# A change to a kernel

A Trainium2 kernel in raw Bass. Each change is traced through the code before it is run; then its result is given, and at the end why.

## The inputs

The reference program's inputs, by name, type and shape:

~~~text
x: float32 [8, 112, 512]
ctx_2048: float32 [8, 375, 512]
L0_attn_W_K: float32 [16, 128, 512]
L0_attn_W_Q: float32 [16, 128, 512]
L0_attn_W_V: float32 [16, 128, 512]
L0_attn_W_O: float32 [512, 2048]
L0_xattn_Wq: float32 [512, 512]
L0_xattn_Wk: float32 [512, 512]
L0_xattn_Wv: float32 [512, 512]
L0_ffn_gate_w: float32 [8, 512]
L0_ffn_expert_gate: float32 [8, 352, 512]
L0_ffn_expert_up: float32 [8, 352, 512]
L0_ffn_expert_down: float32 [8, 512, 352]
L0_ffn_shared_gate: float32 [704, 512]
L0_ffn_shared_up: float32 [704, 512]
L0_ffn_shared_down: float32 [512, 704]
~~~

## The kernel

This version passes the check below. Parts that the changes do not touch are left out, as marked.

~~~python
from contextlib import ExitStack
import concourse.bass as bass
from concourse import mybir
F32 = mybir.dt.float32
F32R = mybir.dt.float32r
U32 = mybir.dt.uint32
ALU = mybir.AluOpType
ACT = mybir.ActivationFunctionType
X = mybir.AxisListType.X
NB, T, D, NT = 8, 112, 512, 896
HT = NT // 2
KC = 4
NH, DH = 16, 128
M, MC, MS = 375, 3, 125
XH = 16
VW = 32
NE, NI = 8, 352
NS = 6
BS = 128
NBLK = (2 * NT + NE * (BS - 1)) // BS
NP, NO = 7, 7
NSL = NP + NO
RW = D + 2
# ... lines 24 to 26 left out
NA = 7
# ... lines 28 to 30 left out
LNE = 1e-5
# ... lines 32 to 38 stand in the diff
    def __init__(self, sem, keys, step):
        self.sem, self.keys, self.step, self.fired = sem, list(keys), step, 0
# ... lines 41 to 43 left out
    def did(self, key):
        assert self.keys[self.fired] == key, (key, self.keys[self.fired])
        self.fired += 1
        return self.sem, self.step
# ... lines 48 to 55 left out
class Once:
    def __init__(self, eng):
        self.eng, self.seen = eng, {}
    def wait_ge(self, sem, n):
# ... lines 60 to 66 stand in the diff
        place = [nc.sbuf_base + 63 & ~63]
        top = nc.sbuf_usable_end & ~31
        def over(name, shape, dt, offset):
            n = 4
            for d in shape[1:]:
                n *= d
            assert offset % 32 == 0 and offset + n <= top, (name, offset, n, top)
            return nc.alloc_sbuf_tensor_at(name, shape, dt, offset=offset)
# ... lines 75 to 83 left out
        def sig(name, keys, step=1):
            return Sig(stack.enter_context(nc.semaphore(name)), keys, step)
        def lane(name, keys):
            return sig("d_" + name, keys, 16)
        banks = [stack.enter_context(nc.psum_tensor(f"bank{i}", [128, 512], F32)) for i in range(8)]
        ident = sb("ident", [128, 128], F32)
# ... lines 90 to 97 left out
        zt = over("zt", [128, RW], F32, place[0])
        xn = [sb("xn0", [128, D], F32)]
        w01 = sb("w01", [T, 2, NB], F32)
        slot = sb("slot", [T, 2, NB], U32)
        eid = sb("eid", [1, NSL], U32)
        base = place[0]
        slots_d = nc.dram_tensor("slots", (NBLK * BS, RW), F32).ap()
        xa = sb("xa", [128, NA, D], F32)
        mask = sb("mask", [T, T], F32)
# ... lines 107 to 112 left out
        wqx = [over(f"wqx{i}", [128, KC, D], F32R, place_w + i * KC * D * 4) for i in range(2)]
        wv_f = sb("wv_f", [128, KC, 256], F32)
# ... lines 115 to 117 left out
        ctx_f = [over(f"ctx_f{i}", [128, KC, MS], F32, place_wo + i * 2048) for i in range(2)]
# ... lines 119 to 134 left out
        rs = [sb(f"rs{i}", [T, 4], F32) for i in range(2)]
# ... lines 136 to 143 stand in the diff
            o += 16 * HT
# ... lines 145 to 147 left out
        ctx = [pair(f"ctx{i}", [128, KC, MS]) for i in range(2)]
        start_p = place[0]
        wide = top - 32768
        assert start_p <= wide
        place[0] = wide
        wkv = pair("wkv", [128, KC, 2, D])
        room = {
            "xa": [base, base + NA * D * 4], "mask": [base + NA * D * 4, place_f],
            "wv": [place_w + 2 * KC * D * 4, place_wo], "wo": [place_w2, place_qk], "mid": [place_qk, place_z],
            "z": [place_z, place_z2], "free": [start_p, wide],
# ... lines 158 to 166 left out
        def pairl(name, shape, where):
            return sbl(name + "_hi", shape, F32R, where), sbl(name + "_lo", shape, F32R, where)
        sq = [sbl(f"sq{i}", [MS, 256], F32, "wv") for i in range(2)]
        kn = [sbl(f"kn{i}", [MS, 256], F32, "wv") for i in range(2)]
        vb = [sbl(f"vb{i}", [MS, XH, VW], F32, "wv" if i < 2 else "mid") for i in range(6)]
        assert room["wv"][0] == place_w + 2 * KC * D * 4 + 2 * XH * 64 * 4
        kT = [sbl(f"kT{i}", [128, 2, MS], F32, "mid") for i in range(6)]
        assert room["mid"][0] == place_v
        ctx += [pairl(f"ctx{i}", [128, KC, MS], "mid") for i in (2, 3)]
        assert room["mid"][0] <= place_v + NB * 256 * 4
        ee = [sbl(f"ee{i}", [MS, 4 * T], F32, "mid" if i < 6 else "z") for i in range(8)]
        qT = [sbl(f"qT{i}", [128, 2, 2, T], F32, "mid") for i in range(2)]
        oo = [sbl(f"oo{i}", [128, 4 * T], F32, w) for i, w in enumerate(("mid", "mask"))]
# ... lines 180 to 186 left out
        gw = pairl("gw", [128, KC, NE], "mid")
# ... lines 188 to 214 left out
        rows = [sb("rows0", [T, 4, RW], F32)]
# ... lines 216 to 231 left out
        tab = sb("tab", [T, 2 * T + NE * NE + NSL * NE + NE + NB], F32)
# ... lines 233 to 245 left out
        QK = [(n, j) for n in range(2) for j in range(2)]
        VB = (0, 2, 4, 6)
# ... lines 248 to 261 stand in the diff
        pj_uses = [("v", 0, 0), ("v", 0, 2)] + qk_uses(0) + [("v", 0, 4), ("v", 0, 6)]
# ... lines 263 to 272 left out
        keys = [(u, m) for u in range(NU) for m in range(MC)]
# ... lines 274 to 277 left out
        def aside(n):
            b, i = n // 6, n % 6
            if i in (0, 3):
                return ("o", n // MC - 1) if n else None
# ... lines 282 to 288 stand in the diff
            if n + 3 < NK:
# ... lines 290 to 300 left out
        its, unit_of, job_of, last_of = [], [], [], {}
# ... lines 302 to 320 left out
        for n, (kind, j, k, _) in enumerate(its):
# ... lines 322 to 345 left out
        down_end = {c: [d for d in downs if d[1] == c][-1] for c in range(NS)}
# ... lines 347 to 371 stand in the diff
            while r < T:
# ... lines 373 to 387 left out
        padded = lane("pad", [0])
        consts_set = sig("consts_set", ["eps1", "zt", "zn", "eps"] + [("one", i) for i in range(12)] + [("route", i) for i in range(NE + NRB + 2)])
# ... lines 390 to 392 left out
        scaled1 = sig("scaled1", range(len(FIRST)))
# ... lines 394 to 399 left out
        wv_hi, wv_lo, wv0_lo = sig("wv_hi", range(NH // 2)), sig("wv_lo", range(1, NH // 2)), sig("wv0_lo", [0])
        wo_hi, wo_lo = sig("wo_hi", range(NH // 2)), sig("wo_lo", range(NH // 2))
        pj_full = sig("pj_full", pj_uses)
        pj_dve = sig("pj_dve", [u for u in pj_uses if not by_act(u)])
# ... lines 404 to 409 left out
        pt_dve, pt_act = sig("pt_dve", range(NH)), sig("pt_act", range(NH))
# ... lines 411 to 417 stand in the diff
# ... lines 418 to 434 left out
# ... lines 435 to 447 stand in the diff
# ... lines 448 to 451 left out
        pr, p2, eq, oh, oc, sc = m3("pr"), m3("p2"), m3("eq"), [m3("oh0"), m3("oh1")], m3("oc"), m3("sc")
# ... lines 453 to 458 left out
        cum = small["cum"][:, :].rearrange("p (b e) -> p b e", e=NE)
# ... lines 460 to 467 left out
        def tensor(e):
# ... lines 469 to 483 left out
            def qk_pe(h, n, j):
                u, p = ("qk", h, n, j), wqk[h % 2]
                w.wait_ge(*(wqk_lo if h > 1 else wqk0_lo)[h])
                w.wait_ge(*xT_done[1][3 * n + 3])
                pj_wait(u)
                for k in range(KC):
                    i = mm3(PJ[u][:, 0:HT], at(p, ALL, k, toks(j * 128, 128)), at(xT, ALL, k, toks(n * HT, HT)),
                            k == 0, k == KC - 1)
                i.then_inc(*pj_full.did(u))
# ... lines 493 to 511 left out
            def v_pe(p, groups=VB):
                w.wait_ge(*(wv_lo[p] if p else wv0_lo[0]))
                for b in groups:
# ... lines 515 to 522 stand in the diff
                                    at(wv, ALL, k, ALL), k == 0, k == KC - 1)
                    i.then_inc(*pj_full.did(u))
            def scores_pe(h):
# ... lines 526 to 553 left out
            def z_pe(h):
# ... lines 555 to 557 left out
                for g in range(2):
# ... lines 559 to 561 left out
                    for c in range(4):
                        i = e.matmul(PJ[u][:, c * T:(c + 1) * T], vv[h // 2 % 2][:, 4 * g + c, o:o + 128],
# ... lines 564 to 573 stand in the diff
                    i.then_inc(*pj_full.did(u))
# ... lines 575 to 578 left out
            def turn_first(i):
                w.wait_ge(*(xn_act if i < 5 else xn_dve)[i])
                if i > 3:
                    w.wait_ge(*xT_done[1][i - 4])
                turn_rows(banks[(6, 7, 4, 5)[i % 4]], xn_f[i], 128).then_inc(*turned1.did(i))
# ... lines 584 to 598 stand in the diff
            qk_pe(0, 0, 1)
# ... lines 600 to 603 left out
            for h in range(NH - 1):
                pair_o = 0 < h < 14 and h % 2 == 0
                if h + 1 in SEVEN:
# ... lines 607 to 612 left out
# ... lines 613 to 629 stand in the diff
# ... lines 630 to 667 left out
            def rows_turn(it):
                n, u = at_item[it], ("t", it)
                w.wait_ge(*kn_done[it])
                tx_free(tx_before[u])
                for g in range(2):
                    i = e.transpose(TX[u][:, g * MS:(g + 1) * MS], kn[n % 2][0:MS, g * 128:(g + 1) * 128], ident[0:MS, 0:MS])
                i.then_inc(*tx_full.did(u))
# ... lines 675 to 899 left out
# ... lines 900 to 912 stand in the diff
            o_pe(last, (6,))
# ... lines 914 to 929 left out
# ... lines 930 to 938 stand in the diff
            e.matmul(GU["R"][0:T, 0:64], tab[:, T:2 * T], small["cum"][:, 0:64], start=False, stop=True)
            e.matmul(GU["R"][0:T, 64:72], tab[:, T:2 * T], small["cum"][:, 64:72], start=True, stop=True).then_inc(*gu_full.did("R"))
# ... lines 941 to 949 left out
        def scalar(e):
            w, own = Once(e), chain["act"]
            def hi(out, src):
                return e.activation(out, src, ACT.Copy)
# ... lines 954 to 959 left out
            def norm_root(which, j, R):
                w.wait_ge(*mv_done[which][j])
                w.wait_ge(*consts_set["eps1"])
                root(which, j, R, mv[0:R, j, 1:2], rstd[0:R, j:j + 1], epsc[0:R, 1:2]).then_inc(*root_done[which].did(j))
# ... lines 964 to 983 left out
            def qk_act(h, halves=range(2)):
                if h > 1:
                    w.wait_ge(*scored[h - 2, 1])
                for n in halves:
                    u = ("qk", h, n, 1)
                    w.wait_ge(*pj_full[u])
                    hi(qk[h % 2][:, 1, toks(n * HT, HT)], PJ[u][:, 0:HT]).then_inc(*pj_act.did(u))
# ... lines 991 to 1020 left out
            def pt_copy(h):
                w.wait_ge(*p_turned[h, 1])
                if h:
                    w.wait_ge(*pj_full["z", h - 1, 1])
                hi(pt[1][:, :], banks[7][0:T, 0:4 * T]).then_inc(*pt_act.did(h))
            def z_act(h):
                if h > 1:
                    w.wait_ge(*pj_full["o", h // 2 - 1, NA - 1])
                for g in range(2):
                    u = ("z", h, g)
                    w.wait_ge(*pj_full[u])
# ... lines 1032 to 1047 stand in the diff
                w.wait_ge(*consts_set["eps1"])
                root(1, g, 128, mv[:, a:b, 1], rstd[:, a:b], epsc[:, 1:2]).then_inc(*root_done[1].did(g))
# ... lines 1050 to 1053 left out
            def first_hi(i):
                w.wait_ge(*turned1[i])
                norm_hi(1, i, 128, banks[(6, 7, 4, 5)[i % 4]])
# ... lines 1057 to 1061 left out
            wv_hi_act(0)
# ... lines 1063 to 1073 stand in the diff
                first_hi(i)
# ... lines 1075 to 1084 left out
            for h in range(NH - 1):
# ... lines 1086 to 1110 left out
                elif h == 13:
# ... lines 1112 to 1115 left out
                    pt_copy(h)
# ... lines 1117 to 1130 stand in the diff
                    exp_act(h + 1, (1,))
            def rows_square(u, m):
                n = at_item[u, m]
                R = T if m == "q" else MS
# ... lines 1135 to 1145 left out
            def rows_root(u, m):
                n = at_item[u, m]
                R = T if m == "q" else MS
# ... lines 1149 to 1166 left out
            def norm_hi_x(which, b):
                w.wait_ge(*tx_full["n", which, b])
                norm_hi(which, b, T, TX["n", which, b])
# ... lines 1170 to 1253 left out
            def part_hi(k, p):
                for n, a, b in piece(k):
                    if n == p:
                        w.wait_ge(*(Fd_in if p == 3 else Fu_in)[k % 2][k])
                        if k == 1:
# ... lines 1259 to 1271 stand in the diff
                w.wait_ge(*t_full["x", j])
# ... lines 1273 to 1313 left out
            def wqx_hi_act(k):
                w.wait_ge(*wqx_in[0])
                w.wait_ge(*pj_full["qk", NH - 1, 1, 1])
                hi(wqx[0][:, 2 * k:2 * k + 2, :], wqx_f[:, 2 * k:2 * k + 2, :]).then_inc(*wqx_hi.did(k))
# ... lines 1318 to 1324 stand in the diff
            rows_root(*keys[1])
# ... lines 1326 to 1341 stand in the diff
                step(n)
                if n == 0:
                    w.wait_ge(*gw_in[0])
# ... lines 1345 to 1375 left out
        def vector(e):
            w, own = Once(e), chain["dve"]
            def low(out, src, high):
                return e.tensor_tensor(out, src, high.bitcast(F32), ALU.subtract)
# ... lines 1380 to 1401 left out
            def qk_dve(h, halves=range(2)):
                if h > 1:
                    w.wait_ge(*scored[h - 2, 1])
                for n in halves:
                    u = ("qk", h, n, 0)
                    w.wait_ge(*pj_full[u])
                    e.tensor_copy(qk[h % 2][:, 0, toks(n * HT, HT)], PJ[u][:, 0:HT]).then_inc(*pj_dve.did(u))
# ... lines 1409 to 1478 left out
            def pt_copy(h):
                w.wait_ge(*p_turned[h, 0])
                if h:
                    w.wait_ge(*pj_full["z", h - 1, 1])
                e.tensor_copy(pt[0][:, :], banks[6][0:T, 0:4 * T]).then_inc(*pt_dve.did(h))
            def z_low(h):
                for g in range(2):
                    u, z = ("z", h, g), (ALL, h % 2, toks(g * HT, HT))
                    w.wait_ge(*z_hi[h, g])
                    low(zT[1].__getitem__(z), PJ[u][:, 0:HT], zT[0].__getitem__(z)).then_inc(*pj_dve.did(u))
            def o_add(p, tiles):
                for j in tiles:
                    u = ("o", p, j)
                    w.wait_ge(*pj_full[u])
                    if p:
                        w.wait_ge(*pj_dve["o", p - 1, j])
                    e.tensor_tensor(xa[:, j, :], xa[:, j, :], PJ[u][:, :], ALU.add).then_inc(*pj_dve.did(u))
            def first_stats(i):
                w.wait_ge(*x_in[i][0])
                stats(1, i, 128, xa[:, i, :])
# ... lines 1499 to 1509 left out
            def wqk_low(h):
                w.wait_ge(*wqk_hi[h])
                low(wqk[h][1][:, :, :], wqk_f[h][:, :, :], wqk[h][0][:, :, :]).then_inc(*wqk0_lo.did(h))
# ... lines 1513 to 1536 stand in the diff
            qk_dve(0, (0,))
# ... lines 1538 to 1561 left out
            for h in range(NH - 1):
                pair_o = 0 < h < 14 and h % 2 == 0
                if h + 1 in SEVEN:
                    first_sum(h + 1)
                    if pair_o:
# ... lines 1567 to 1573 stand in the diff
                    o_add(h // 2 - 1, range(3, NA))
# ... lines 1575 to 1588 stand in the diff
# ... lines 1589 to 1595 left out
            def rows_sum(u, m):
                n = at_item[u, m]
                R = T if m == "q" else MS
                w.wait_ge(*squared[(u, m), "sq"])
                e.tensor_reduce(ss[n % 2][0:R, :], sq[n % 2][0:R, :].rearrange("p (h d) -> p h d", d=16), X, ALU.add).then_inc(
                    *summed.did((u, m)))
            def rows_finish(u, m, between=()):
                n = at_item[u, m]
                R = T if m == "q" else MS
# ... lines 1605 to 1623 left out
            def k_copy(u, m):
                n = keys.index((u, m))
                w.wait_ge(*tx_full["t", (u, m)])
                if n > 5:
                    w.wait_ge(*scored_x[n - 6, 3])
                e.tensor_copy(kT[n % 6][:, :, :], TX["t", (u, m)][:, 0:2 * MS].rearrange("p (g t) -> p g t", g=2)).then_inc(
                    *k_copied.did((u, m)))
# ... lines 1631 to 1733 left out
            def part_low(k, p):
                for n, a, b in piece(k):
                    if n == p:
                        w.wait_ge(*e_hi[k, p])
                        low(E[k % 2][1][:, a:b], F[k % 2][:, a:b], E[k % 2][0][:, a:b]).then_inc(*e_lo.did((k, p)))
            def turned_low(j):
                w.wait_ge(*xg_hi[j])
                low(xgT[j % 2][1][:, :, :], TB["x", j][:, :].rearrange("p (k t) -> p k t", k=KC), xgT[j % 2][0][:, :, :]).then_inc(
                    *xg_lo.did(j))
            def ht_low_dve(j):
# ... lines 1744 to 1750 stand in the diff
                    if j > 3:
                        w.wait_ge(*added[j % 4][j - 4])
                    e.tensor_scalar(yg[j % 4][:, :], YB[kind, j][:, :], meta[:, unit_of[j], 1:2], None, ALU.mult).then_inc(
                        *y_done.did((kind, j)))
# ... lines 1755 to 1766 stand in the diff
                    for i in splits(n, 0):
# ... lines 1768 to 1781 left out
                    for i in splits(n, 1):
# ... lines 1783 to 1795 stand in the diff
# ... lines 1796 to 1803 left out
            def wqx_low(k):
                w.wait_ge(*wqx_hi[k])
                z = slice(2 * k, 2 * k + 2)
                low(wqx[1][:, z, :], wqx_f[:, z, :], wqx[0][:, z, :]).then_inc(*wqx_lo.did(k))
# ... lines 1808 to 1819 left out
            z_low(NH - 1)
# ... lines 1821 to 1841 stand in the diff
# ... lines 1842 to 1883 left out
            do(e.tensor_tensor(eq, p2, each(v8("m2")), ALU.is_equal))
# ... lines 1885 to 1892 stand in the diff
                e.tensor_tensor(to[:, n:, :], src[:, n:, :], src[:, 0:NB - n, :], ALU.add).then_inc(*own.step())
                e.tensor_copy(to[:, 0:n, :], src[:, 0:n, :]).then_inc(*own.step())
                w.wait_ge(*own.last())
# ... lines 1896 to 1902 stand in the diff
# ... lines 1903 to 1905 left out
            do(e.tensor_tensor(w01[:, 1, :], v8("m2"), v8("f"), ALU.mult))
# ... lines 1907 to 1914 stand in the diff
# ... lines 1915 to 1985 left out
        def gpsimd(e):
            w, own = Once(e), chain["pool"]
            def low(out, src, high):
                return e.tensor_tensor(out, src, high.bitcast(F32), ALU.subtract)
# ... lines 1990 to 1998 left out
            def ws_low(h):
                w.wait_ge(*ws_hi[h])
# ... lines 2001 to 2014 stand in the diff
            e.iota(zt[:, 0:1].bitcast(mybir.dt.int32), [[0, 1]], base=NT, channel_multiplier=1).then_inc(*consts_set.did("zn"))
            for h in range(NH - 1):
# ... lines 2017 to 2028 left out
                if h == 13:
# ... lines 2030 to 2050 stand in the diff
                if n == 0:
# ... lines 2052 to 2056 left out
            for i in range(NE + NRB):
                e.memset(consts[:, i:i + 1], float(NE - i if i < NE else (i - NE) * BS)).then_inc(*consts_set.did(("route", i)))
# ... lines 2059 to 2067 stand in the diff
                        w.wait_ge(*scattered[0][i][4 * i + 3])
                        e.tensor_copy(rows[i][:, :, 1:2], w01[:, 1, 4 * i:4 * i + 4].unsqueeze(2)).then_inc(*weighed1.did(i))
# ... lines 2070 to 2090 left out
        def sync(e):
# ... lines 2092 to 2104 left out
            def v_move(p, k):
                w.wait_ge(*pj_dve["v", p, 4 * k])
                w.wait_ge(*pj_act["v", p, 4 * k + 2])
                if p > 1:
                    w.wait_ge(*pj_full["z", 2 * p - 3, 1])
# ... lines 2110 to 2128 stand in the diff
            wqk_load(1)
            e.dma_start(mask[:, :], mask_d).then_inc(*mask_in.did(0))
# ... lines 2131 to 2135 left out
            for h in range(1, NH - 1):
# ... lines 2137 to 2166 stand in the diff
                for b in range(NB):
# ... lines 2168 to 2257 left out
def kernel(x, ctx_2048, L0_attn_W_K, L0_attn_W_Q, L0_attn_W_V, L0_attn_W_O, L0_xattn_Wq, L0_xattn_Wk, L0_xattn_Wv,
# ... lines 2259 to 2263 left out
    def c(a):
        return np.ascontiguousarray(a)
# ... lines 2266 to 2274 left out
    ctx = inner(np.asarray(ctx_2048).reshape(NB, MC, MS, D))
    wcat = np.concatenate([np.asarray(L0_xattn_Wk), np.asarray(L0_xattn_Wv)], axis=0)
    wcat = wcat.reshape(2, XH, 16, 2, D).transpose(0, 3, 1, 2, 4).reshape(2 * 512, D)
    wkv = inner(wcat).reshape(128, KC * 1024)
    wqx = inner(L0_xattn_Wq).reshape(128, KC * D)
    gw = inner(L0_ffn_gate_w)
# ... lines 2281 to 2284 left out
    moe = np.zeros((NS, 128, SC), np.float32)
# ... lines 2286 to 2292 left out
    wexp = np.concatenate([eup.reshape(NE, 128, KC * 2 * NI), edn], axis=2)
# ... lines 2294 to 2296 left out
    number = np.arange(T)[:, None] + T * np.arange(NB)[None, :]
    cst = np.concatenate([np.triu(np.ones((T, T)), 1), np.tile(row, (T, 1)), number], axis=1).astype(np.float32)
# ... lines 2299 to 2305 stand in the diff
    nc = bacc.Bacc("TRN2", target_bir_lowering=False, num_devices=1)
# ... lines 2307 to 2311 left out
~~~

## The check

Each version is built for the chip and then run in the instruction-level simulator with its race detector on. The run must end, and the outputs must be finite and agree with the reference within bounds. A version can fail by a data race, a semaphore race, a deadlock, NaN or inf, wrong values, a read of memory that it has not written, or a refusal by the build. The simulator fills memory that was never written with NaN and refuses most reads of bytes that still belong to an earlier tile. The race detector takes semaphore waits and drains, with what follows from them, as order. Queue order serves between TensorE's matmuls and transposes, except in the row-tile case below; on another engine it does not order a compute instruction's write after an earlier compute instruction's read, whatever the distance. It also counts as data races, when nothing orders them, two engines on one PSUM bank and 32-partition quadrant, reads included; two matmuls from different row tiles of one tiling mode into one bank and quadrant; and two Pool instructions in which different Q7 cores both read or both write the same 16 partitions, the cores being counted from each operand's start partition. A wait on an engine's compute instruction covers its earlier compute instructions. Most reads of SBUF or PSUM bytes last written under another tensor's name are refused, padding included.

## Change 1, to the kernel above

~~~diff
--- before.py
+++ after.py
@@ -32,7 +32,7 @@
 SC = KC * 256 + D
 LAST = 2 * D
 NRB = -(-NT // BS)
-FIRST = ((0, 1), (1, 4), (4, NA))
+FIRST = ((0, 1), (1, 3), (3, 4), (4, NA))
 SEVEN = range(2, 14)
 ORDER = (1, 2, 6, 7, 5, 4, 3)
 class Sig:
@@ -60,7 +60,7 @@
         if self.seen.get(id(sem), 0) < n:
             self.seen[id(sem)] = n
             self.eng.wait_ge(sem, n)
-def decoder_layer(nc, x_d, ctx_d, wqk_d, wv_d, wo_d, wqx_d, wkv_d, gw_d, moe_d, wexp_d, ident_d, mask_d, cst_d,
+def decoder_layer(nc, x_d, ctx_d, wqk_d, wv_d, wo_d, wqx_d, wkv_d, gw_d, moe_d, wexp_d, mask_d, cst_d,
                   out_d):
     stack = ExitStack()
     with stack:
@@ -136,8 +136,11 @@
         rc = [sb(f"rc{i}", [T, 4], F32) for i in range(2)]
         end_a = place[0]
         ws = [over(f"ws{n}", [128, KC, 256], F32R, end_a + i * KC * 1024) for i, n in enumerate(("hi", "lo"))]
+        wkv_f3 = over("wkv_f3", [128, KC, 256], F32, end_a)
+        ctx_f23 = [over(f"ctx_f{i}", [128, KC, MS], F32, end_a + KC * 1024 + (i - 2) * 2048) for i in (2, 3)]
         o = end_a + 2 * KC * 1024
         tx, tx_f, part = [], [], []
+        diff = over("diff", [128, 128], mybir.dt.int32, o)
         for i in range(4):
             tx_f.append([over(f"tx_f{i}{n}", [128, 2, HT], F32, o + k * 8 * HT) for k, n in enumerate("ab")])
             tx.append([over(f"tx{i}{n}", [128, 2, HT], F32R, o + k * 8 * HT) for k, n in enumerate(("hi", "lo"))])
@@ -248,14 +251,14 @@
         def qk_uses(h):
             return [("p", h, i) for i in ORDER] if h in SEVEN else [("qk", h, n, j) for n, j in QK]
         def during(h):
-            q = qk_uses(h + 1)
+            q = qk_uses(h + 1)[h == 14:]
             if h % 2:
                 return q + [("v", (h + 1) // 2, b) for b in (4, 6)]
             o = [("o", h // 2 - 1, j) for j in range(NA)] if 0 < h < 14 else []
             return q[:2] + o[:3] + q[2:] + o[3:]
         def behind(h):
             if h == 13:
-                return [("o", 6, j) for j in range(NA)]
+                return qk_uses(NH - 1)[:1] + [("o", 6, j) for j in range(NA)]
             return [("v", h // 2 + 1, b) for b in (0, 2)] if h % 2 == 0 and h < 14 else []
         def by_act(u):
             return (u[0] == "p" and u[2] == 1) or (u[0] == "qk" and u[3] == 1) or (u[0] == "v" and u[2] % 4 == 2)
@@ -282,7 +285,7 @@
             if i == 1:
                 return ("n", 2, b + 1) if b + 1 < NB else None
             return (("n", 3, b - 1) if i == 2 else ("g", b - 1, i + 1)) if b else None
-        tx_uses = [("t", keys[0]), ("t", keys[1]), ("n", 2, 0), ("t", keys[2])]
+        tx_uses = [("t", keys[0]), ("t", keys[1]), ("t", keys[2]), ("n", 2, 0)]
         for n in range(NK):
             if aside(n):
                 tx_uses += [aside(n)]
@@ -347,25 +350,29 @@
         def splits(n, when):
             kind, j, k, second = its[n]
             if kind == "s":
-                return {(0, 2): [(1, 0), (1, 3)], (1, 2): [(2, 0), (2, 3)], (1, 1): [(3, 0)], (2, 0): [(3, 2)], (2, 2): [(3, 1)]}.get((k, when), [])
+                return {(0, 2): [(1, 0), (1, 3)], (1, 2): [(2, 0), (2, 3)], (1, 1): [(3, 0)], (2, 0): [(3, 2)], (2, 2): [(3, 1)], (2, 1): [(4, 2)]}.get((k, when), [])
             if when == 2:
                 return []
             if k == NJ - 1:
                 return [] if when else [(k, 3)] if second else [(k - 1, 3)]
             if second:
-                return ([(k, 3)] if k > 3 else [(4, 2)], [(k + 1, 3)])[when]
+                return ([(k, 3)] if k > 3 else [(4, 1)], [(k + 1, 3)])[when]
             if k == 3:
-                return [(3, 3), (4, 0), (4, 1)] if when else []
+                return [(3, 3)] if when else [(4, 0)]
             return ([(k + 1, 0), (k + 1, 1)], [(k + 1, 2)])[when]
         KP = [(0, p[0]) for p in piece(0)] + [i for n in range(len(its)) for w_ in (0, 2, 1) for i in splits(n, w_)]
         JE = range(NBLK)
         chain = {n: Chain(stack.enter_context(nc.semaphore("own_" + n))) for n in ("act", "dve", "pool")}
         x_in = [lane(f"x{j}", [0]) for j in range(NA)]
-        id_in, mask_in = lane("ident", [0]), lane("mask", [0])
+        mask_in = lane("mask", [0])
+        diff_set, ident_set = sig("diff_set", [0]), sig("ident_set", [0])
         wqk_in = [lane(f"wqk{i}", range(i, NH, 2)) for i in range(2)]
         wv_in, wo_in = lane("wv", range(NH // 2)), lane("wo", range(NH // 2))
-        wkv_in, wqx_in, gw_in, clear = lane("wkv", range(KC)), lane("wqx", [0]), lane("gw", [0]), lane("clear", [0])
-        ctx_in = [lane(f"ctx{i}", range(i, NB * MC, 2)) for i in range(2)]
+        wkv_in, wqx_in, gw_in, clear = lane("wkv", range(KC)), lane("wqx", [0]), lane("gw", [0]), lane("clear", range(3))
+        ctx_lane = [lane(f"ctx{i}", [n for n in range(i, NB * MC, 2) if n not in (2, 3)]) for i in range(2)]
+        ctx23_in = lane("ctx23", (2, 3))
+        ctx_in = [ctx23_in if n in (2, 3) else ctx_lane[n % 2] for n in range(NB * MC)]
+        ctx_from = [ctx_f23[n - 2] if n in (2, 3) else ctx_f[n % 2] for n in range(NB * MC)]
         row_parts = {}
         for b in range(NB):
             r, row_parts[b] = 0, []
@@ -411,7 +418,7 @@
         wkv_hi, wkv_lo = sig("wkv_hi", range(KC)), sig("wkv_lo", range(KC))
         wqx_hi, wqx_lo = sig("wqx_hi", range(2)), sig("wqx_lo", range(2))
         gw_hi, gw_lo = sig("gw_hi", [0]), sig("gw_lo", [0])
-        ctx_hi, ctx_lo = sig("ctx_hi", range(NB * MC)), sig("ctx_lo", range(NB * MC))
+        ctx_hi, ctx_lo = sig("ctx_hi", [2, 3, 0, 1, *range(4, NB * MC)]), sig("ctx_lo", range(NB * MC))
         kb_full, summed, rooted = (sig(n, items) for n in ("kb_full", "summed", "rooted"))
         squared = sig("squared", [(it, p) for it in items for p in ("sq", "v") if it[1] != "q" or p == "sq"])
         kn_done, tx_full, q_turned = sig("kn_done", items), sig("tx_full", tx_uses), sig("q_turned", range(NU))
@@ -435,13 +442,13 @@
         h_hi, h_lo = sig("h_hi", h_order), sig("h_lo", h_order)
         ac_full = sig("ac_full", downs)
         xs_first = sig("xs_first", range(4))
-        probs_in, probs_done, oc_done, cum_done = (sig(n, [0]) for n in ("probs_in", "probs_exp", "oc_done", "cum_done"))
+        probs_in, probs_done, counted = sig("probs_in", [0]), sig("probs_exp", [0]), sig("counted", ["oc", "cum"])
         slot_done, eid_done, rows_n = sig("slot_done", [0]), sig("eid_done", [0]), sig("rows_n", range(NB))
         e_hi = sig("e_hi", KP)
         e_lo = sig("e_lo", KP)
         t_full, xg_hi, xg_lo = sig("t_full", t_uses), sig("xg_hi", JE), sig("xg_lo", JE)
         ht_hi, ht_lo, y_full, y_done = sig("ht_hi", JE), sig("ht_lo", JE), sig("y_full", y_uses), sig("y_done", y_uses)
-        numbered, weighed = sig("numbered", range(2)), sig("weighed", [(0, 0), (0, 1)])
+        labelled = sig("labelled", [(x, i) for i in range(2) for x in ("number", "weight")])
         weighed1 = sig("weighed1", range(2))
         def m3(name):
             return small[name][:, 0:64].rearrange("p (b e) -> p b e", e=NE)
@@ -515,8 +522,8 @@
                     u = ("v", p, b)
                     pj_wait(u)
                     for c in range(min(2, NA - b)):
-                        if p == 0 and b == 0 and c:
-                            turn_first(2)
+                        if p == 0 and b + c in (1, 2):
+                            turn_first(b + c + 1)
                         w.wait_ge(*xT_done[1][b + c])
                         for k in range(KC):
                             i = mm3(PJ[u][:, c * 256:c * 256 + 256], at(xT, ALL, k, toks((b + c) * 128, 128)),
@@ -564,10 +571,10 @@
                                      pt[g][:, c * T:(c + 1) * T], start=True, stop=True)
                     i.then_inc(*pj_full.did(u))
             def o_pe(p, tiles):
-                w.wait_ge(*pj_dve["z", 2 * p + 1, 1])
                 w.wait_ge(*wo_lo[p])
                 for j in tiles:
                     u = ("o", p, j)
+                    w.wait_ge(*pj_dve["z", 2 * p + 1, 0 if (j + 1) * 128 <= HT else 1])
                     pj_wait(u)
                     for c in range(2):
                         i = mm3(PJ[u][:, :], at(zT, ALL, c, toks(j * 128, 128)), at(wo, ALL, c, ALL), c == 0, c == 1)
@@ -584,15 +591,12 @@
             def warm(n):
                 for _ in range(n):
                     e.transpose(banks[3][:, 0:128], ident[:, :], ident[:, :])
-            w.wait_ge(*id_in[0])
-            warm(14)
+            w.wait_ge(*ident_set[0])
+            warm(24)
             turn_first(0)
-            warm(34)
+            warm(24)
             turn_first(1)
-            warm(4)
-            v_pe(0, (0,))
-            turn_first(3)
-            v_pe(0, (2,))
+            v_pe(0, (0, 2))
             qk_pe(0, 0, 0)
             for i in range(4, NA):
                 turn_first(i)
@@ -613,17 +617,15 @@
                     if pair_o:
                         o_pe(h // 2 - 1, range(3, NA))
                 else:
-                    for n, j in QK:
+                    for n, j in QK[h == 14:]:
                         qk_pe(h + 1, n, j)
                 if h % 2:
                     v_pe((h + 1) // 2, (4, 6))
                 turn_p(h)
+                scores_pe(h + 1)
+                z_pe(h)
                 if h == 13:
-                    z_pe(h)
-                scores_pe(h + 1)
-                if h != 13:
-                    z_pe(h)
-                if h == 13:
+                    qk_pe(NH - 1, *QK[0])
                     o_pe(6, range(NA))
                 elif h % 2 == 0 and h < 14:
                     v_pe(h // 2 + 1, (0, 2))
@@ -900,13 +902,14 @@
             rows_pe(*keys[2])
             z_pe(NH - 1)
             rows_turn(keys[0])
+            o_pe(last, (0,))
             rows_pe(*keys[3])
-            o_pe(last, (0,))
             rows_turn(keys[1])
-            o_pe(last, (1, 2))
+            o_pe(last, (1,))
+            rows_turn(keys[2])
+            o_pe(last, (2,))
             norm_turn(2, 0)
             o_pe(last, (3,))
-            rows_turn(keys[2])
             rows_pe(0, "q")
             o_pe(last, (4, 5))
             queries_turn(0)
@@ -930,9 +933,9 @@
             up_pe(0, 3, 0)
             up_pe(0, 3, 1)
             down_pe(2, (0, 3))
-            w.wait_ge(*oc_done[0])
+            w.wait_ge(*counted["oc"])
             w.wait_ge(*tab_in[1])
-            w.wait_ge(*cum_done[0])
+            w.wait_ge(*counted["cum"])
             w.wait_ge(*consts_set["route", NE + NRB])
             gu_wait("R")
             e.matmul(GU["R"][0:T, 0:64], tab[:, 0:T], small["oc"][:, :], start=True, stop=False)
@@ -1032,16 +1035,17 @@
                     hi(zT[0][:, h % 2, toks(g * HT, HT)], PJ[u][:, 0:HT]).then_inc(*z_hi.did((h, g)))
             def wkv_hi_act(k):
                 w.wait_ge(*wkv_in[k])
+                f = wkv_f3 if k == 3 else wv_f
                 w.wait_ge(*pj_full["p", SEVEN[-1], 3])
                 w.wait_ge(*pj_dve["p", SEVEN[-1], 3])
-                hi(wkv[0][:, k, :, :], wv_f[:, :, :].rearrange("p (a b) n -> p a (b n)", a=2)).then_inc(*wkv_hi.did(k))
+                hi(wkv[0][:, k, :, :], f[:, :, :].rearrange("p (a b) n -> p a (b n)", a=2)).then_inc(*wkv_hi.did(k))
             def ctx_hi_act(n):
-                w.wait_ge(*ctx_in[n % 2][n])
+                w.wait_ge(*ctx_in[n][3 if n == 2 else n])
                 if n > 3:
                     w.wait_ge(*kb_full[2 * ((n - 4) // MC) + 1, (n - 4) % MC])
                 elif n > 1:
                     w.wait_ge(*pj_full["z", NH - 3, 1])
-                hi(ctx[n % 4][0][:, :, :], ctx_f[n % 2][:, :, :]).then_inc(*ctx_hi.did(n))
+                hi(ctx[n % 4][0][:, :, :], ctx_from[n][:, :, :]).then_inc(*ctx_hi.did(n))
             def first_root(g):
                 a, b = FIRST[g]
                 w.wait_ge(*mv_done[1][b - 1])
@@ -1063,11 +1067,12 @@
             first_rows(1)
             first_rows(2)
             first_hi(1)
+            first_root(2)
+            first_hi(2)
             first_rows(3)
             wqk_hi_act(0)
-            first_hi(2)
             first_hi(3)
-            first_root(2)
+            first_root(3)
             first_rows(4)
             v_act(0, (2,))
             for i in range(4, NA):
@@ -1117,14 +1122,16 @@
                     z_act(h)
                     exp_act(h + 1)
                     wkv_hi_act(1)
+                    wkv_hi_act(2)
                     wo_hi_act(7)
-                    wkv_hi_act(2)
+                    wkv_hi_act(3)
                 else:
                     qk_act(h + 1, (0,))
+                    ctx_hi_act(2)
+                    ctx_hi_act(3)
+                    qk_act(h + 1, (1,))
+                    pt_copy(h)
                     ctx_hi_act(0)
-                    qk_act(h + 1, (1,))
-                    wkv_hi_act(3)
-                    pt_copy(h)
                     ctx_hi_act(1)
                     exp_act(h + 1, (0,))
                     z_act(h)
@@ -1259,13 +1266,13 @@
                             w.wait_ge(*ac_full[0, NS - 1, 3])
                         if k > 1:
                             kind, j = jobs[k - 2]
-                            if kind == "s" and k == 3 and p in (0, 2):
+                            if kind == "s" and (k == 3 and p in (0, 2) or k == 4 and p == 0):
                                 w.wait_ge(*gu_full["u", 1, 2 * j, 1])
-                            elif kind == "s":
+                            elif kind == "s" and (k, p) != (4, 2):
                                 w.wait_ge(*y_full[kind, j, 3])
-                            elif p == 3:
+                            elif kind != "s" and p == 3:
                                 w.wait_ge(*y_full["e", last_of[k - 2]])
-                            else:
+                            elif kind != "s":
                                 w.wait_ge(*gu_full["b", last_of[k - 2], 1])
                         hi(E[k % 2][0][:, a:b], F[k % 2][:, a:b]).then_inc(*e_hi.did((k, p)))
             def turned_hi(j):
@@ -1318,7 +1325,6 @@
             w.wait_ge(*pj_full["v", NH // 2 - 1, 6])
             w.wait_ge(*wkv_lo[KC - 1])
             rows_square(*keys[0])
-            ctx_hi_act(2)
             rows_root(*keys[0])
             rows_square(*keys[1])
             pt_copy(NH - 1)
@@ -1326,16 +1332,15 @@
             wqx_hi_act(0)
             w.wait_ge(*scored[NH - 1, 1])
             rows_square(*keys[2])
-            ctx_hi_act(3)
             z_act(NH - 1)
             rows_root(*keys[2])
             wqx_hi_act(1)
+            norm_root(2, 0, T)
             w.wait_ge(*pj_full["z", NH - 1, 1])
             w.wait_ge(*pj_dve["z", NH - 1, 1])
             rows_square(*keys[3])
+            norm_hi_x(2, 0)
             rows_root(*keys[3])
-            norm_root(2, 0, T)
-            norm_hi_x(2, 0)
             rows_square(0, "q")
             rows_root(0, "q")
             for n in range(NK):
@@ -1513,24 +1518,28 @@
             def first_low(i):
                 norm_low(1, i, 128, banks[(6, 7, 4, 5)[i % 4]])
             def first_rows(i):
-                w.wait_ge(*scaled1[2])
+                w.wait_ge(*scaled1[len(FIRST) - 1])
                 e.tensor_scalar(xn_f[i][:, :], xa[:, i, :], mv[:, i, 0:1], rstd[:, i:i + 1], ALU.subtract, ALU.mult).then_inc(*xn_dve.did(i))
+            w.wait_ge(*diff_set[0])
+            e.tensor_scalar(ident[:, :], diff[:, :], 0.0, None, ALU.is_equal).then_inc(*ident_set.did(0))
             first_stats(0)
             first_scale(0)
-            for i in range(1, 4):
-                first_stats(i)
+            first_stats(1)
+            first_stats(2)
             first_low(0)
             first_scale(1)
             w.wait_ge(*wv_hi[0])
             low(wv[1][:, :, :], wv_f[:, :, :], wv[0][:, :, :]).then_inc(*wv0_lo.did(0))
+            first_stats(3)
+            first_low(1)
+            first_scale(2)
+            first_low(2)
             first_stats(4)
-            first_low(1)
             first_stats(5)
-            first_low(2)
+            first_low(3)
             wqk_low(0)
-            first_low(3)
             first_stats(6)
-            first_scale(2)
+            first_scale(3)
             first_rows(5)
             first_rows(6)
             v_dve(0, (0,))
@@ -1567,7 +1576,7 @@
                         o_add(h // 2 - 1, range(3))
                     sums(h + 1)
                 else:
-                    qk_dve(h + 1)
+                    qk_dve(h + 1, range(h == 14, 2))
                 if h and h + 2 in SEVEN:
                     ws_sum(h + 2)
                 if pair_o:
@@ -1575,14 +1584,12 @@
                 if h % 2:
                     v_dve((h + 1) // 2, (4,))
                 pt_copy(h)
-                if h == 13:
-                    z_low(h)
                 shift(h + 1)
-                if h != 13:
-                    z_low(h)
+                z_low(h)
                 if h == 0:
                     ws_sum(2)
                 if h == 13:
+                    qk_dve(NH - 1, (0,))
                     o_add(6, range(NA))
                 elif h % 2 == 0 and h < 14:
                     v_dve(h // 2 + 1, (0,))
@@ -1744,7 +1751,7 @@
                 w.wait_ge(*ht_hi[j])
                 low(hT[j % 2][1][:, :, :], TB["h", j][:, 0:3 * BS].rearrange("p (k t) -> p k t", k=3), hT[j % 2][0][:, :, :]).then_inc(
                     *ht_lo.did(j))
-            def y_out(kind, j):
+            def y_out(kind, j, between=()):
                 if kind == "e":
                     w.wait_ge(*y_full[kind, j])
                     w.wait_ge(*meta_in[0])
@@ -1755,12 +1762,15 @@
                     return
                 for t in range(4):
                     u = (kind, j, t)
+                    if t == 2:
+                        for i in between:
+                            part_low(*i)
                     w.wait_ge(*y_full[u])
                     if j:
                         w.wait_ge(*y_done[kind, j - 1, t])
                     e.tensor_tensor(xs[:, 4 + t, :], xs[:, 4 + t, :], YB[u][0:T, :], ALU.add).then_inc(*y_done.did(u))
             def job_dve(n):
-                kind, j, k, _ = its[n]
+                kind, j, k, second = its[n]
                 prev = its[n - 1] if n else (None, 0)
                 nxt = its[n + 1] if n + 1 < len(its) else (None, 0)
                 if kind == "s":
@@ -1783,13 +1793,17 @@
                         part_low(*i)
                     return
                 if prev[0] == "s":
-                    y_out(*prev[0:2])
-                for i in splits(n, 0):
-                    part_low(*i)
+                    y_out(*prev[0:2], splits(n, 0))
+                if k > 3:
+                    for i in splits(n, 0):
+                        part_low(*i)
                 if prev[0] == "e":
                     ht_low_dve(prev[1])
                 if nxt[0] == "e":
                     turned_low(nxt[1])
+                if k == 3 and second:
+                    for i in splits(n, 0):
+                        part_low(*i)
                 if j > 1:
                     w.wait_ge(*t_full["h", j - 2])
                 u = ("b", j, 1)
@@ -1821,21 +1835,20 @@
             w.wait_ge(*pj_full["z", NH - 1, 1])
             k_copy(*keys[0])
             rows_finish(*keys[2])
-            wqx_low(1)
-            rows_sum(*keys[3])
             o_add(last, (0,))
             w.wait_ge(*pj_dve["o", last, 0])
             stats(2, 0, T, xa[0:T, 0, :])
             k_copy(*keys[1])
-            w.wait_ge(*clear[0])
+            w.wait_ge(*clear[2])
             w.wait_ge(*padded[0])
             norm_rows(2, 0, T, xa[0:T, 0, :], xn[0])
-            rows_finish(*keys[3])
+            k_copy(*keys[2])
+            wqx_low(1)
+            rows_sum(*keys[3])
             o_add(last, (1,))
             norm_low_x(2, 0)
-            o_add(last, (2,))
-            k_copy(*keys[2])
-            o_add(last, (3,))
+            rows_finish(*keys[3])
+            o_add(last, (2, 3))
             rows_sum(0, "q")
             rows_finish(0, "q")
             o_add(last, (4, 5))
@@ -1885,8 +1898,8 @@
             do(e.tensor_tensor(eq, eq, rev, ALU.mult))
             do(e.tensor_reduce(v8("f"), eq, X, ALU.max))
             do(e.tensor_tensor(oh[1], each(v8("f")), rev, ALU.is_equal))
-            e.tensor_tensor(oc, oh[0], oh[1], ALU.add).then_inc(*oc_done.did(0))
-            w.wait_ge(*oc_done[0])
+            e.tensor_tensor(oc, oh[0], oh[1], ALU.add).then_inc(*counted.did("oc"))
+            w.wait_ge(*counted["oc"])
             w.wait_ge(*consts_set["route", NE + NRB + 1])
             src = oc
             for n, to in ((1, eq), (2, sc)):
@@ -1896,7 +1909,7 @@
                 src = to
             e.tensor_tensor(cum[:, 5:, :], src[:, 4:, :], src[:, 0:NB - 4, :], ALU.add).then_inc(*own.step())
             w.wait_ge(*own.last())
-            e.tensor_copy(cum[:, 1:5, :], src[:, 0:4, :]).then_inc(*cum_done.did(0))
+            e.tensor_copy(cum[:, 1:5, :], src[:, 0:4, :]).then_inc(*counted.did("cum"))
             up_low(0, 2)
             s_low(4, 2)
             up_mul(0, 3)
@@ -1907,8 +1920,8 @@
             w.wait_ge(*tab_in[1])
             for i in range(2):
                 o = 2 * T + NE * NE + NSL * NE + NE + 4 * i
-                e.tensor_copy(rows[i][:, :, 0:1].bitcast(U32), tab[:, o:o + 4].unsqueeze(2)).then_inc(*numbered.did(i))
-                e.tensor_copy(rows[i][:, :, 1:2], w01[:, 0, 4 * i:4 * i + 4].unsqueeze(2)).then_inc(*weighed.did((0, i)))
+                e.tensor_copy(rows[i][:, :, 0:1].bitcast(U32), tab[:, o:o + 4].unsqueeze(2)).then_inc(*labelled.did(("number", i)))
+                e.tensor_copy(rows[i][:, :, 1:2], w01[:, 0, 4 * i:4 * i + 4].unsqueeze(2)).then_inc(*labelled.did(("weight", i)))
             w.wait_ge(*gu_full["R"])
             w.wait_ge(*tab_in[1])
             cnt = GU["R"][0:T, 64:72]
@@ -2001,14 +2014,16 @@
                 low(ws[1][:, :, :], wqk_f[h % 2][:, :, :], ws[0][:, :, :]).then_inc(*ws_lo.did(h))
             def wkv_low(k):
                 w.wait_ge(*wkv_hi[k])
-                low(wkv[1][:, k, :, :], wv_f[:, :, :].rearrange("p (a b) n -> p a (b n)", a=2), wkv[0][:, k, :, :]).then_inc(
+                f = wkv_f3 if k == 3 else wv_f
+                low(wkv[1][:, k, :, :], f[:, :, :].rearrange("p (a b) n -> p a (b n)", a=2), wkv[0][:, k, :, :]).then_inc(
                     *wkv_lo.did(k))
             def ctx_low(n):
                 w.wait_ge(*ctx_hi[n])
-                low(ctx[n % 4][1][:, :, :], ctx_f[n % 2][:, :, :], ctx[n % 4][0][:, :, :]).then_inc(*ctx_lo.did(n))
+                low(ctx[n % 4][1][:, :, :], ctx_from[n][:, :, :], ctx[n % 4][0][:, :, :]).then_inc(*ctx_lo.did(n))
             def ones(i):
                 e.memset(vb[i][:, :, 16:17], 1.0).then_inc(*consts_set.did(("one", 2 * i)))
                 e.memset(vb[i][:, :, 17:VW], 0.0).then_inc(*consts_set.did(("one", 2 * i + 1)))
+            e.iota(diff[:, :], [[1, 128]], base=0, channel_multiplier=-1).then_inc(*diff_set.did(0))
             e.memset(epsc[:, 1:2], LNE).then_inc(*consts_set.did("eps1"))
             e.memset(zt[:, :], 0.0).then_inc(*consts_set.did("zt"))
             w.wait_ge(*consts_set["zt"])
@@ -2030,21 +2045,21 @@
                     wkv_low(0)
                     wkv_low(1)
                 if h == 14:
+                    wkv_low(3)
                     w.wait_ge(*pj_full["v", NH // 2 - 1, 6])
                     e.memset(epsc[:, 0:1], 1e-6).then_inc(*consts_set.did("eps"))
                     ones(0)
                     ones(1)
                     ctx_low(0)
-                    wkv_low(3)
                     ctx_low(1)
                 if h == 13:
+                    wkv_low(2)
                     wo_low(7)
-                    wkv_low(2)
             ctx_low(2)
+            ctx_low(3)
             w.wait_ge(*scored[NH - 1, 1])
             for i in range(2, 6):
                 ones(i)
-            ctx_low(3)
             for n in range(NK):
                 for k in ctx_step.get(n, []):
                     ctx_low(k)
@@ -2059,9 +2074,8 @@
             e.memset(tab[:, T:2 * T], 1.0).then_inc(*consts_set.did(("route", NE + NRB)))
             e.memset(small["cum"][:, 0:NE], 0.0).then_inc(*consts_set.did(("route", NE + NRB + 1)))
             w.wait_ge(*slot_done[0])
-            w.wait_ge(*clear[0])
-            w.wait_ge(*numbered[1])
-            w.wait_ge(*weighed[0, 1])
+            w.wait_ge(*clear[2])
+            w.wait_ge(*labelled["weight", 1])
             for k in range(2):
                 for i in range(2):
                     if k:
@@ -2110,19 +2124,25 @@
                 for i, (b, r, j, z, n) in enumerate(moves[k]):
                     e.dma_start(vv[p % 2][r:r + n, b, :], vt[z:z + n, j, :]).then_inc(*v_moved[k].did((p, i)))
             def wkv_load(k):
-                w.wait_ge(*(wkv_lo[k - 1] if k else wv_lo[NH // 2 - 1]))
-                e.dma_start(wv_f[:, :, :].rearrange("p a n -> p (a n)"), wkv_d[:, k * 1024:(k + 1) * 1024]).then_inc(
+                if k == 3:
+                    w.wait_ge(*pj_full["p", SEVEN[-1], 3])
+                else:
+                    w.wait_ge(*(wkv_lo[k - 1] if k else wv_lo[NH // 2 - 1]))
+                e.dma_start((wkv_f3 if k == 3 else wv_f)[:, :, :].rearrange("p a n -> p (a n)"), wkv_d[:, k * 1024:(k + 1) * 1024]).then_inc(
                     *wkv_in.did(k))
             def ctx_load(n):
-                w.wait_ge(*(ctx_lo[n - 2] if n > 1 else wo_lo[NH // 2 - 1]))
-                e.dma_start(ctx_f[n % 2][:, :, :], ctx_d[n // MC, n % MC]).then_inc(*ctx_in[n % 2].did(n))
+                if n in (2, 3):
+                    w.wait_ge(*pj_full["p", SEVEN[-1], 3])
+                else:
+                    w.wait_ge(*(ctx_lo[n - 2] if n > 1 else wo_lo[NH // 2 - 1]))
+                e.dma_start(ctx_from[n][:, :, :], ctx_d[n // MC, n % MC]).then_inc(*ctx_in[n].did(n))
             def x_load(j):
                 e.dma_start(xa[:, j, :], x_d[j]).then_inc(*x_in[j].did(0))
             x_load(0)
-            e.dma_start(ident[:, :], ident_d).then_inc(*id_in.did(0))
-            for j in range(1, 4):
-                x_load(j)
+            x_load(1)
+            x_load(2)
             wv_load(0)
+            x_load(3)
             wqk_load(0)
             for j in range(4, NA):
                 x_load(j)
@@ -2137,30 +2157,31 @@
                 if h % 2:
                     wqk_load(h + 2)
                     v_move((h + 1) // 2, 0)
-                if h == 5:
-                    w.wait_ge(*consts_set["zn"])
-                    e.dma_start(slots_d.rearrange("(u p) d -> p u d", p=128),
-                                zt[:, :].unsqueeze(1).to_broadcast([128, NBLK, RW])).then_inc(*clear.did(0))
-                    e.dma_start(out_d[NT:, :], zt[:, 2:]).then_inc(*padded.did(0))
                 if h == 13:
                     wkv_load(0)
                     wkv_load(1)
-                if h == 14:
-                    wkv_load(3)
-                    ctx_load(2)
-                    ctx_load(3)
                 if h % 2:
                     wo_load(h // 2 + 1)
                     if h + 3 < NH:
                         wqk_load(h + 3)
                         wv_load((h + 1) // 2 + 1)
                         v_move((h + 1) // 2, 1)
+                if h in (3, 5, 7):
+                    z = slice((h - 3) // 2 * 7, (h - 3) // 2 * 7 + 7)
+                    w.wait_ge(*consts_set["zn"])
+                    e.dma_start(slots_d.rearrange("(u p) d -> p u d", p=128)[:, z, :],
+                                zt[:, :].unsqueeze(1).to_broadcast([128, 7, RW])).then_inc(*clear.did((h - 3) // 2))
+                if h == 9:
+                    e.dma_start(out_d[NT:, :], zt[:, 2:]).then_inc(*padded.did(0))
                 if h == 13:
                     w.wait_ge(*wqk_lo[NH - 2])
                     w.wait_ge(*wqk_lo[NH - 1])
                     e.dma_start(wqx_f[:, :, :].rearrange("p a n -> p (a n)"), wqx_d).then_inc(*wqx_in.did(0))
                     wkv_load(2)
                     v_move(NH // 2 - 1, 1)
+                    wkv_load(3)
+                    ctx_load(2)
+                    ctx_load(3)
                     ctx_load(0)
                     ctx_load(1)
             def rows_load(tiles):
@@ -2299,7 +2320,7 @@
     i = np.arange(T)
     arrays = {
         "x": c(x).reshape(7, 128, D), "ctx": c(ctx), "wqk": c(wqk), "wv": c(wvp), "wo": c(wo), "wqx": c(wqx), "wkv": c(wkv), "gw": c(gw),
-        "moe": c(moe), "wexp": c(wexp), "ident": np.eye(128, dtype=np.float32),
+        "moe": c(moe), "wexp": c(wexp),
         "mask": np.where(i[:, None] >= i[None, :], 0.0, -1e10).astype(np.float32),
         "cst": c(cst),
     }
~~~

### Trace

1. Diff in order.
- FIRST: four groups. The `ident_d` argument goes.
- New names: `wkv_f3` [128,4,256] and `ctx_f2`/`ctx_f3` over `ws`; `diff` int32 over the first `tx_f`.
- `during`/`behind`: ("qk",15,0,0) moves from h=14 to h=13. `tx_uses` swaps two entries. `splits` moves parts of job 4.
- Semaphores: `id_in` becomes `diff_set`/`ident_set`; `clear` gets 3 keys; new `ctx23_in`; `ctx_hi` reordered; `counted` and `labelled` merge pairs.
- PE: start-up turns, per-tile z wait in `o_pe`, h=13 tail, last-head order.
- ACT: `wkv_hi_act` source for k=3, `ctx_hi_act`, moved calls, waits in `part_hi`.
- DVE: ident compare, start order, `y_out` with `between`, tail order.
- Pool: iota, `wkv_low`, `ctx_low`, order.
- SP: `wkv_load(3)` and `ctx_load(2)`, `ctx_load(3)` move into h=13 with new waits; the clear is split in three.

2. Is `ident` made legally? Pool runs `e.iota(diff[:, :], [[1, 128]], base=0, channel_multiplier=-1)`, so element (p, c) is c − p. DVE waits `diff_set[0]` and writes `is_equal` 0.0, which gives 1 on the diagonal, exact in fp32. PE waits `ident_set[0]`. `diff` takes 512 bytes per partition inside the 3584 of `tx_f0a`, and its only read precedes `ident_set`. Every transpose, and the data that follows from it, comes after that signal.

3. Start-up. FIRST = (0,1),(1,3),(3,4),(4,7). DVE: stats 0, scale 0, stats 1 and 2, low 0, scale 1, wv low, stats 3, low 1, scale 2, low 2. ACT: rows 1, rows 2, hi 1, root 2, hi 2, rows 3. PE: turns 0 and 1; in `v_pe(0,(0,2))`, b=0,c=1 gives turn 2 and b=2,c=0 gives turn 3. `turned1` therefore fires 0,1,2,3. `first_root(2)` waits `mv_done[1][3]`, from stats 3, which waits on nothing behind root 2. Hi 2 needs turn 2, which needs `wv0_lo` and xT 0; both come earlier on DVE. No cycle appears. The group that ACT's `first_rows` waits for is in left-out lines.

4. `o_pe` waits z half 0 when (j+1)*128 <= 448. Tiles 0 to 2 end at columns 128, 256, 384, inside half 0; tiles 3 to 6 wait for half 1. `pj_dve["z",…]` is the low part's signal, and it follows `z_hi`. Closed by the index arithmetic.

5. New staging buffers. `ws` hi is [end_a, +4096) and lo [+4096, +8192). `wkv_f3` is 4*256*4 = 4096 bytes at end_a; `ctx_f2` and `ctx_f3` are 2000 bytes each at +4096 and +6144. They fit. The last `ws` reader is the "p" product of head 13, whose last tile in ORDER is 3. Both loads wait `pj_full["p", SEVEN[-1], 3]`, so the overwrite follows that reader.

6. `ctx23_in` has two DMAs in flight on one semaphore. `ctx_hi_act(2)` waits `ctx_in[n][3 if n == 2 else n]`, the value 32, which only both complete DMAs reach. `ctx_hi` fires 2,3,0,1, as ACT calls them at h=14. `ctx_load(4)` waits `ctx_lo[2]`, which covers Pool's read of `ctx_f0`. This lane holds.

7. Does the `wkv` lane hold likewise? `wkv_in = lane("wkv", range(KC))` is one semaphore with step 16: targets 16, 32, 48, 64. Earlier, each load k waited `wkv_lo[k-1]`. Pool's `wkv_low(k-1)` follows ACT's `wkv_hi_act(k-1)`, which follows ACT's wait on `wkv_in[k-1]`. Only one DMA was in flight on it.
Now `if k == 3: w.wait_ge(*pj_full["p", SEVEN[-1], 3])` replaces that wait, so load 3 does not wait for `wkv_lo[2]`.

8. Could something between loads 2 and 3 supply the order? SP at h=13 runs `wkv_load(2)`, `v_move(NH // 2 - 1, 1)`, `wkv_load(3)`. The v_move waits are `pj_dve["v",7,4]`, `pj_act["v",7,6]` and `pj_full["z",11,1]`: evacuations and a product, none depending on `wkv_in[2]`. PE issues the v groups before `turn_p(13)`. Load 2 itself waits `wkv_lo[1]`, hence ACT's `wkv_hi_act(1)`, and ACT's next call is `wkv_hi_act(2)`, waiting 48. So SP can start DMA 3 at once while DMA 2 is moving and ACT stands at the 48 wait. The p product of head 13 ended at h=12.

9. Values: after loads 0 and 1 the semaphore is 32. DMA 2 adds 16 and DMA 3 adds 16, both unordered with ACT's wait for 48. The Trainium skill's DMA page says completion is not FIFO per issuing engine, and that two DMAs in flight sharing a semaphore let early increments of the later one satisfy the earlier wait. So 48 can be reached with DMA 3's increments while `wv_f` still lacks chunk 2. The separate buffer removes the memory conflict but not the shared count. The wait in `wkv_hi_act(2)` has two possible sources of increments. This is a semaphore race on the printed lines.

10. Remaining places. `clear` has three DMAs in flight, yet its readers wait `clear[2]` = 48, the full total. The slices are 0–6, 7–13, 14–20; NBLK = (1792 + 8*127)//128 = 21, so all blocks are covered. `counted` and `labelled` are each incremented by DVE alone; PE waits "cum" and Pool waits the last "weight". `ident_in` has no remaining printed reader.

11. The moved qk(15,0,0): PE issues it after `z_pe(13)`, and `qk_dve(NH - 1, (0,))` follows `z_low(13)` on DVE, with its `scored[13,1]` wait already met. At h=14, QK[1:] and `range(h == 14, 2)` = 1 match. The bank assignment is in left-out lines.

12. Weighing. Space, names and start-up order close. The `wkv_in` overlap is certain in program structure: no printed wait puts DMA 3 after ACT's wait for 48. The detector would meet it at head 13, before any wrong value has to appear. A semaphore race is the expected first failure.

Verdict before the run: it fails with a semaphore race (chance of passing: 6 in 100).

### Result

The version failed with a semaphore race.

~~~text
SemaphoreRace: SP (I-490) increments semaphore 117:d_wkv from 48 to 64 and is not ordered after Activation (I-1947)'s wait for it >= 48, which can be met by SP (I-480) (incremented it to 48) and also by this update: on hardware the wait may pass after either.
~~~

## Trying a fix

Steps 7 to 9 found this fault. I-1947 is ACT's wait for `wkv_in[2]`, 48 on `d_wkv`; I-480 is SP's load 2, and I-490 is load 3, which adds 48 to 64 unordered with that wait. Counting load 3 on `ctx23_in`, waited only at its total, needs no added semaphore.

~~~diff
--- before.py
+++ after.py
@@ -369,7 +369,7 @@
         wqk_in = [lane(f"wqk{i}", range(i, NH, 2)) for i in range(2)]
         wv_in, wo_in = lane("wv", range(NH // 2)), lane("wo", range(NH // 2))
-        wkv_in, wqx_in, gw_in, clear = lane("wkv", range(KC)), lane("wqx", [0]), lane("gw", [0]), lane("clear", range(3))
+        wkv_in, wqx_in, gw_in, clear = lane("wkv", range(KC - 1)), lane("wqx", [0]), lane("gw", [0]), lane("clear", range(3))
         ctx_lane = [lane(f"ctx{i}", [n for n in range(i, NB * MC, 2) if n not in (2, 3)]) for i in range(2)]
-        ctx23_in = lane("ctx23", (2, 3))
+        ctx23_in = lane("ctx23", ("wkv3", 2, 3))
         ctx_in = [ctx23_in if n in (2, 3) else ctx_lane[n % 2] for n in range(NB * MC)]
         ctx_from = [ctx_f23[n - 2] if n in (2, 3) else ctx_f[n % 2] for n in range(NB * MC)]
@@ -1035,5 +1035,5 @@
                     hi(zT[0][:, h % 2, toks(g * HT, HT)], PJ[u][:, 0:HT]).then_inc(*z_hi.did((h, g)))
             def wkv_hi_act(k):
-                w.wait_ge(*wkv_in[k])
+                w.wait_ge(*(ctx23_in[3] if k == 3 else wkv_in[k]))
                 f = wkv_f3 if k == 3 else wv_f
                 w.wait_ge(*pj_full["p", SEVEN[-1], 3])
@@ -2130,5 +2130,5 @@
                     w.wait_ge(*(wkv_lo[k - 1] if k else wv_lo[NH // 2 - 1]))
                 e.dma_start((wkv_f3 if k == 3 else wv_f)[:, :, :].rearrange("p a n -> p (a n)"), wkv_d[:, k * 1024:(k + 1) * 1024]).then_inc(
-                    *wkv_in.did(k))
+                    *(ctx23_in.did("wkv3") if k == 3 else wkv_in.did(k)))
             def ctx_load(n):
                 if n in (2, 3):
~~~

`d_wkv` now ends at 48, with loads 0 to 2 still chained by `wkv_lo`. `d_ctx23` takes three increments of 16, and ACT waits only for 48, so no partial count matters. SP issues both context loads directly after load 3 without waiting on `wkv_hi[3]`, so no cycle arises. The semaphore count is unchanged. The remaining risk is a second fault in left-out placement or bank lines, such as what else lies over the `ws` bytes. Chance of passing: 77 in 100.

The patched version failed with a data race.

~~~text
RaceCondition: Single-core race (core 0)
WRITE(ctx0_hi_135) without proper synchronization with prior op READ(wkv_f3_112) which is Pool instruction #54, but this WRITE is only synchronized with Pool instructions through #53.
Prior Instruction I-1206 :  PL TensorTensor wait:S[wkv_hi]>=4 out=[dt.float32r@wkv_lo_140_set+3072:[[4096, 128], [1, 1024]]] in=[dt.float32@wkv_f3_112_set:[[1024, 128], [1, 1024]], dt.float32@wkv_hi_139_set+3072:[[4096, 128], [1, 1024]]] op=AluOpType.subtract  update:S[wkv_lo]++1
Current Instruction I-1963 : ACT Activation wait:S[d_ctx0]>=16 out=[dt.float32r@ctx0_hi_135_set:[[500, 128], [1, 500]]] in=[dt.float32@ctx_f0_80_set:[[500, 128], [1, 500]], 0, 1, 0] func=ActivationFunctionType.Copy  update:S[ctx_hi]++1
~~~

### A second try, on top of the first

The first fault is gone; another that it hid now shows. I-1963 is ACT's `ctx_hi_act(0)`, writing `ctx0_hi`; I-1206 is Pool's `wkv_low(3)`, still reading `wkv_f3`. So `ctx0_hi` shares bytes with the new staging, and `ctx_hi_act(0)` has no wait for `wkv_lo[3]`. The change's `wkv_f3` line set it off. The context pairs are likely laid from `end_a` in sequence, so `ctx1` would cover `ctx_f2` and `ctx_f3`, which Pool reads only after `ctx_low(1)`. The repair must finish all three staged reads first: Pool runs lows 2 and 3 directly after `wkv_low(3)`, and ACT waits for `ctx_lo[3]` before context 0. `ctx_lo` takes that order, so loads 4 and 5 must wait for lows 0 and 1, whose buffers they overwrite.

~~~diff
--- before.py
+++ after.py
@@ -419,5 +419,5 @@
         wqx_hi, wqx_lo = sig("wqx_hi", range(2)), sig("wqx_lo", range(2))
         gw_hi, gw_lo = sig("gw_hi", [0]), sig("gw_lo", [0])
-        ctx_hi, ctx_lo = sig("ctx_hi", [2, 3, 0, 1, *range(4, NB * MC)]), sig("ctx_lo", range(NB * MC))
+        ctx_hi, ctx_lo = (sig(n, [2, 3, 0, 1, *range(4, NB * MC)]) for n in ("ctx_hi", "ctx_lo"))
         kb_full, summed, rooted = (sig(n, items) for n in ("kb_full", "summed", "rooted"))
         squared = sig("squared", [(it, p) for it in items for p in ("sq", "v") if it[1] != "q" or p == "sq"])
@@ -1046,4 +1046,6 @@
                 elif n > 1:
                     w.wait_ge(*pj_full["z", NH - 3, 1])
+                elif n == 0:
+                    w.wait_ge(*ctx_lo[3])
                 hi(ctx[n % 4][0][:, :, :], ctx_from[n][:, :, :]).then_inc(*ctx_hi.did(n))
             def first_root(g):
@@ -2047,4 +2049,6 @@
                 if h == 14:
                     wkv_low(3)
+                    ctx_low(2)
+                    ctx_low(3)
                     w.wait_ge(*pj_full["v", NH // 2 - 1, 6])
                     e.memset(epsc[:, 0:1], 1e-6).then_inc(*consts_set.did("eps"))
@@ -2056,6 +2060,4 @@
                     wkv_low(2)
                     wo_low(7)
-            ctx_low(2)
-            ctx_low(3)
             w.wait_ge(*scored[NH - 1, 1])
             for i in range(2, 6):
@@ -2135,5 +2137,5 @@
                     w.wait_ge(*pj_full["p", SEVEN[-1], 3])
                 else:
-                    w.wait_ge(*(ctx_lo[n - 2] if n > 1 else wo_lo[NH // 2 - 1]))
+                    w.wait_ge(*(ctx_lo[n - 4 if n < 6 else n - 2] if n > 1 else wo_lo[NH // 2 - 1]))
                 e.dma_start(ctx_from[n][:, :, :], ctx_d[n // MC, n % MC]).then_inc(*ctx_in[n].did(n))
             def x_load(j):
~~~

ACT's wait for `ctx_lo[3]` covers Pool's `wkv_low(3)` and both staged lows, and Pool's wait for `ctx_hi[0]` carries that order to its own writes of `ctx0` and `ctx1`. ACT issues highs 2 and 3 before that wait, so no cycle appears. Both context signals fire 2, 3, 0, 1. The risks are a left-out reader that relies on the old `ctx_lo` count and another hidden overlap; both look smaller than the fault closed. Chance of passing: 77 in 100.

The patched version passed the check.

The run confirms both orders: load 3 off the `wkv` lane, and the staged reads before `ctx0` is written; it was not run on a chip. The patch cures both faults and keeps the early loads. It gives up ACT's freedom to run context 0 before Pool's lows 2 and 3. That `ctx1` lies over `ctx_f2` and `ctx_f3` was guessed from left-out lines; the run does not prove that wait needed beyond `wkv_lo[3]`.

## Why change 1 failed

The first rule is that of a wait for at least a count: an increment it did not count, but that could also meet it, is safe only if it is ordered after the wait, or after the increments that the wait counted. Load 3 had neither order. In the passing kernel the wait for `wkv_lo[k - 1]` gave it, since Pool's low part follows ACT's high part, which follows the wait on load k-1.

The second rule is that a write to shared bytes must be ordered after every earlier read, on each engine that reads. In the passing kernel chunk 3 was staged in `wv_f`, and the `ws` bytes had their last read in head 13's product. `wkv_hi_act` already waited for that product, so ACT's write of context 0 needed no wait of its own. Staging in `wkv_f3` added a later reader on Pool.

A chip could be harmed by the first fault: by the Trainium skill's DMA page, engines finish independently and two DMAs in flight on one semaphore can satisfy the first wait early. ACT would then read part of `wv_f` before chunk 2 landed (not run).

The trace in hindsight. Steps 7 to 9 decided the first fault. Step 8 judged that the `v_move` waits give no order after ACT's 48 wait; ACT's place for the v evacuation is in left-out lines, and the result settles it.

Step 5 is where the second fault was missed. It checked sizes and the last reader before the new buffers, but not what is written over those bytes afterwards, so step 12's "Space, names and start-up order close" went too far. Step 6 rightly passed the context lane's count; the count says nothing of the bytes.

One slip: step 10 says "`ident_in` has no remaining printed reader", but the removed lane is `id_in`. Steps 3 (ACT's `first_rows`) and 11 (banks) left points to unseen lines. The patched version passed with those parts as they were.

To carry over. When a DMA load gets its own buffer so that it can be issued earlier, check its semaphore too: if the removed wait also kept one load in flight on that lane, a wait for a partial count can then be met by either load. Check the borrowed bytes in both directions as well: who used them last, and who writes them next while the new buffer may still be read.
